# A change to a kernel

A Trainium2 kernel in Tile. Each change is traced through the code before it is run; then its result is given, and at the end why.

## The inputs

From the reference program:

~~~python
kernel_name = 'mk_adaln_d2_jaxref_r8_4f40ed'
~~~

The reference program's inputs, by name, type and shape:

~~~text
L0_attn_x: float32 [16, 512, 128]
L0_attn_w_attn: float32 [128, 384]
L0_attn_w_proj: float32 [128, 128]
L0_ffn_W_r: float32 [128, 128]
L0_ffn_W_k: float32 [128, 128]
L0_ffn_W_v: float32 [128, 128]
L0_ffn_mu_r: float32 [128]
L0_ffn_mu_k: float32 [128]
L0_c: float32 [16, 128]
L0_wmod: float32 [128, 768]
L1_attn_Wq: float32 [128, 128]
L1_attn_Wk: float32 [128, 128]
L1_attn_Wv: float32 [128, 128]
L1_attn_Wg: float32 [128, 128]
L1_attn_Wo: float32 [128, 128]
L1_attn_gn_w: float32 [128]
L1_attn_gn_b: float32 [128]
L1_ffn_Wqkv: float32 [384, 128]
L1_ffn_bqkv: float32 [384]
L1_ffn_Wo: float32 [128, 128]
L1_ffn_bo: float32 [128]
L1_ffn_g1: float32 [128]
L1_ffn_be1: float32 [128]
L1_ffn_g2: float32 [128]
L1_ffn_be2: float32 [128]
L1_ffn_Wg: float32 [8, 128]
L1_ffn_W1: float32 [8, 128, 512]
L1_ffn_b1: float32 [8, 512]
L1_ffn_W2: float32 [8, 512, 128]
L1_ffn_b2: float32 [8, 128]
L1_c: float32 [16, 128]
L1_wmod: float32 [128, 768]
~~~

## The kernel

This version passes the check below. Parts that the changes do not touch are left out, as marked.

~~~python
import math
from contextlib import ExitStack
import numpy as np
import concourse.bass as bass
import concourse.tile as tile
from concourse import mybir
from concourse._compat import with_exitstack
from concourse.masks import make_identity
F32 = mybir.dt.float32
BF16 = mybir.dt.bfloat16
U32, I32 = mybir.dt.uint32, mybir.dt.int32
AF = mybir.ActivationFunctionType
ALU = mybir.AluOpType
AX = mybir.AxisListType
P = 128
B, T, C = 16, 512, 128
NH, HD = 16, 8
MH, MD = 4, 32
NE, DF = 8, 512
NFC = DF // P
NBLK = 16
CH = 32
NCH = T // CH
NG = T // P
NC = P // CH
HV = HD + 1
RG, RH = 4, 4
GRP = 8
DUO = 2 * B
WIDTH = 4
NTILE = 4
NBANK = 6
NVAL, NATT = 3, 2
ND = P // DUO
LN_EPS = 1e-5
DEN_EPS = 1e-6
NEG = -1e30
TS = 2 * P
REGION = B * T + TS
SPARE = NE * REGION
FIRST, PICKS = 5, 2
NPAIR = (B * T // TS) - PICKS * (NBLK - FIRST + 1)
NSLOT = NPAIR + NE - 1
NPART = NPAIR * 2
R_X, R_ID, R_G, R_RES, R_END = np.cumsum([0, C, 1, C, C]).tolist()
E_W1, E_W2, E_B1, E_B2, E_END = np.cumsum([0, DF, DF, NFC, 1]).tolist()
NONE = 1 << 20
V_MUR, V_MUK, V_GNW, V_GNB, V_BQ, V_BK, V_BV, V_BO, V_G1, V_BE1, V_G2, V_BE2 = range(12)
NVEC = 12
NMOD = 7
NGATE = NMOD - 1
A_C0, A_WMOD0, A_ATTN, A_PROJ, A_R, A_K, A_V, A_END = np.cumsum(
    [0, B, 6 * C, 3 * C, C, C, C, C]
).tolist()
B_C1, B_WMOD1, B_Q, B_K, B_V, B_G, B_O, B_QKV, B_O2, B_GATE, B_END = np.cumsum(
    [0, B, 6 * C, C, C, C, C, C, 3 * C, C, NE]
).tolist()
(
    K_BLK, K_OWN, K_HEAD, K_CAUSAL, K_RANK, K_MASK, K_COS, K_SIN, K_TRI, K_TOK, K_SLOT, K_FILL, K_REG,
    K_NEXT, K_TIE, K_EXP, K_END,
) = np.cumsum(
    [0, P, RH * HV, RH, CH, NE, P, 2 * T, 2 * T, P, 4 * NBLK, NSLOT, NPART, NE, 2 * NE, 2 * NE, 2 * NE]
).tolist()
def constants():
    f32 = np.float32
    c = np.zeros((P, K_END), f32)
    r = np.arange(P)
    c[:, K_BLK : K_BLK + P] = r[:, None] // HD == r[None, :] // HD
    c[:, K_OWN : K_OWN + RH * HV] = r[:, None] % RH == np.arange(RH * HV)[None, :] // HV
    c[:, K_HEAD : K_HEAD + RH] = r[:, None] % RH == np.arange(RH)[None, :]
    c[:, K_CAUSAL : K_CAUSAL + CH] = r[:, None] % CH <= np.arange(CH)[None, :]
    c[:, K_RANK : K_RANK + NE] = NE - np.arange(NE, dtype=f32)
    same = r[:, None] % DUO // B == r[None, :] % DUO // B
    c[:, K_MASK : K_MASK + P] = np.where(same, f32(0.0), f32(NEG))
    time = np.arange(T).reshape(NC, NG, CH).transpose(1, 0, 2).ravel()
    inv_freq = f32(1.0) / f32(10000.0) ** (np.arange(0, HD, 2, dtype=f32) / f32(HD))
    freqs = inv_freq[r % (RH * HD) // RH % (HD // 2)][:, None] * time.astype(f32)[None, :]
    head = r // (RH * HD) * RH + r % RH
    gamma = 1.0 - 2.0 ** (-5.0 - head.astype(np.float64))
    decay = gamma[:, None] ** (time.astype(np.float64) - T // 2)[None, :]
    for a, by in enumerate((decay * HD**-0.5, 1.0 / decay)):
        c[:, K_COS + a * T : K_COS + (a + 1) * T] = np.cos(freqs) * by
        c[:, K_SIN + a * T : K_SIN + (a + 1) * T] = np.sin(freqs) * by
    c[:, K_TRI : K_TRI + P] = r[:, None] < r[None, :]
    group = np.arange(4 * NBLK)
    c[:, K_TOK : K_TOK + 4 * NBLK] = (r % B * T + r // B)[:, None] + GRP * group[None, :]
    c[:, K_SLOT : K_SLOT + NSLOT] = np.arange(NSLOT)
    c[:, K_FILL : K_FILL + NPART] = P * np.arange(NPART)
    place = np.arange(2 * NE)
    c[:, K_REG : K_REG + NE] = REGION * np.arange(NE)
    c[:, K_NEXT : K_NEXT + 2 * NE] = REGION * (place % NE) + TS * (place // NE)
    c[:, K_TIE : K_TIE + 2 * NE] = place / (2 * NE)
    c[:, K_EXP : K_EXP + 2 * NE] = place % NE
    return c
class Begun(list):
    pass
class Chain:
    def __init__(self, steps, ready, of=None):
        self.steps, self.ready, self.of, self.parts = steps, ready, of, 0
def queued(chains, apart, width):
    chains, whole, running, begin, free = iter(chains), [], [], 0.0, 0.0
    until = dict.fromkeys("PVAG", 0.0)
    while True:
        while len(whole) < width and (steps := next(chains, None)) is not None:
            chain = Chain(steps, max(begin, free))
            whole.append(chain)
            running.append(chain)
            begin = chain.ready + apart
        if not running:
            return
        first = min(running, key=lambda chain: chain.ready)
        took = next(first.steps, None)
        if took is None:
            running.remove(first)
            if first.of is None:
                assert first is whole.pop(0), "a chain's buffers are those of the one that ends first"
                free = first.ready
                continue
            if first.of is first:
                continue
            first.of.parts -= 1
            first.of.ready = max(first.of.ready, first.ready)
            if first.of.parts == 0:
                running.append(first.of)
            continue
        if isinstance(took, Begun):
            for steps in took:
                chain = Chain(steps, first.ready)
                chain.of = chain
                running.append(chain)
            continue
        if not isinstance(took, str):
            first.parts = len(took)
            running.remove(first)
            running += [Chain(steps, first.ready, first) for steps in took]
            continue
        for stage in took.split(";"):
            ends = [first.ready]
            for part in stage.split("|"):
                engine, us = part.lstrip("+")[0], float(part.lstrip("+")[1:])
                end = max(first.ready, until.get(engine, 0.0)) + us
                if engine in until:
                    until[engine] = end
                if part[0] != "+":
                    ends.append(end)
            first.ready = max(ends) + 0.1
@with_exitstack
def tile_adaln(ctx: ExitStack, tc: tile.TileContext, x, wa, wb, vec, wex, const, out):
    nc = tc.nc
    mm = nc.tensor.matmul
    tt, ts = nc.vector.tensor_tensor, nc.vector.tensor_scalar
    stt = nc.vector.scalar_tensor_tensor
    cp = ctx.enter_context(tc.tile_pool(name="const", bufs=1))
    dp = ctx.enter_context(tc.tile_pool(name="dram", bufs=1, space=bass.MemoryType.DRAM))
    res_rows = dp.tile([B * T, C], F32, name="res_rows")
    sorted_rows = dp.tile([SPARE + TS, R_END], F32, name="sorted_rows")
    h_rows = dp.tile([B * T, C], F32, name="h_rows")
    mod_rows = dp.tile([B, NMOD * C], F32, name="mod_rows")
    wa_sb = cp.tile([P, A_END], F32, name="wa_sb")
    vec_sb = cp.tile([P, NVEC], F32, name="vec_sb")
    con = cp.tile([P, K_END], F32, name="con")
    wb_sb = cp.tile([P, B_END], F32, name="wb_sb")
# ... lines 163 to 167 left out
    wk = blocks.enter_context(tc.tile_pool(name="work", bufs=1))
    rp = blocks.enter_context(tc.tile_pool(name="rec", bufs=1))
    p1 = blocks.enter_context(tc.tile_pool(name="ps1", bufs=1, space=bass.MemoryType.PSUM))
    def bank_at(n):
        return p1.tile([P, T], F32, tag=f"bank{n}", name="bank")
    turn = [0]
    def next_bank():
        turn[0] += 1
        return bank_at(turn[0] % NBANK)
    def own(b, shape, tag, bufs=1):
        return wk.tile(shape, F32, tag=f"{tag}{b % WIDTH}", name=tag, bufs=bufs)
    def of_set(a, shape, tag):
        return wk.tile(shape, F32, tag=f"{tag}_{a}", name=tag, bufs=1)
    def work(tag, b, bufs=1):
        return own(b, [P, T], tag, bufs)
    free_values, free_sets, free_scores = list(range(NVAL)), list(range(NATT)), [0]
    free_banks = list(range(NBANK))
    def taken(free):
        while not free:
            yield "D0.5"
        return free.pop(0)
    held = {}
    def banks(n):
        while len(free_banks) < n:
            yield "D0.5"
        got = []
        for _ in range(n):
            at = free_banks.pop(0)
            t = bank_at(at)
            held[id(t)] = (at, t)
            got.append(t)
        return got
    def bank():
        (t,) = yield from banks(1)
        return t
    def back(*tiles):
        for t in tiles:
            free_banks.append(held.pop(id(t))[0])
    def loaded(b):
        t = own(b, [P, NG, C], "x")
        nc.sync.dma_start(out=t, in_=x[b].rearrange("(g p) c -> p g c", p=P))
        return t
    X = {b: loaded(b) for b in range(WIDTH)}
    def wcol(sb, at, n=C):
        return sb[:, at : at + n]
    def v(i):
        return vec_sb[:, i : i + 1]
    def groups(t):
        return t.rearrange("p (g m) -> p g m", m=P)
    ident = cp.tile([P, P], F32, name="ident")
    make_identity(nc, ident)
    blk = wcol(con, K_BLK)
    own_head = wcol(con, K_OWN, RH * HV)
    causal = wcol(con, K_CAUSAL, CH)
    mask = wcol(con, K_MASK)
    lneps = cp.tile([P, 1], F32, name="lneps")
    nc.gpsimd.memset(lneps, LN_EPS)
    eps4 = cp.tile([P, NG], F32, name="eps4")
    nc.gpsimd.memset(eps4, LN_EPS)
    power = cp.tile([P, NG], F32, name="power")
    nc.gpsimd.memset(power, -0.5)
    avg = cp.tile([P, P], F32, name="avg")
    nc.gpsimd.memset(avg, 1.0 / C)
    cen = cp.tile([P, P], F32, name="cen")
    tt(cen, ident, avg, ALU.subtract)
    keep = rp.tile([P, RH * HV, NCH], F32, name="keep")
    nc.gpsimd.memset(keep, 1.0)
    nc.gpsimd.memset(keep[:, :, 0:1], 0.0)
    v_heads, v_chunks, states, values, v_rows = [], [], [], [], []
    for n in range(NVAL):
        t = rp.tile([P, NCH, RH, RG * HV], F32, name=f"v_heads{n}")
        nc.gpsimd.memset(t, 0.0)
        v_heads.append(t)
        t = rp.tile([P, NG, 2, NH * HV], F32, name=f"v_chunks{n}")
        nc.vector.memset(t, 0.0)
        v_chunks.append(t)
        t = rp.tile([P, NG, NH, HV], F32, name=f"values{n}")
        nc.gpsimd.memset(t, 1.0)
        values.append(t)
        v_rows.append(dp.tile([CH, NCH, NH * HV], F32, name=f"v_rows{n}"))
    for n in range(NATT):
        t = rp.tile([P, RG, RH * HV, NCH], F32, name=f"states{n}")
        nc.gpsimd.memset(t, 0.0)
        states.append(t)
    wrot = cp.tile([P, 2, P], F32, name="wrot")
    wqk = wcol(wb_sb, B_Q, 2 * C).rearrange("p (n d) -> p n d", d=RH * HD)
# ... lines 254 to 257 left out
    t_ps = next_bank()
    nc.tensor.transpose(t_ps[:, 0:C], wcol(wb_sb, B_V), ident)
    wvt = cp.tile([P, C], F32, name="wvt")
    nc.vector.tensor_copy(wvt, t_ps[:, 0:C])
    cen_h = cp.tile([P, P], F32, name="cen_h")
    ts(cen_h, blk, -1.0 / HD, None, ALU.mult)
    tt(cen_h, cen_h, ident, ALU.add)
    wv_ps = next_bank()
    mm(wv_ps[:, 0:C], lhsT=wvt, rhs=cen_h, start=True, stop=True)
    wv1 = cp.tile([P, C], F32, name="wv1")
    nc.vector.tensor_copy(wv1, wv_ps[:, 0:C])
    mu = vec_sb[:, V_MUR : V_MUK + 1]
    omu = cp.tile([P, 2], F32, name="omu")
    ts(omu, mu, -1.0, 1.0, ALU.mult, ALU.add)
    def modulation(sb, at_c, at_w, name):
        ct = sb[:, at_c : at_c + B]
        sg = cp.tile([P, B], F32, name=name + "_sg")
# ... lines 275 to 285 left out
        m = cp.tile([P, 6, B], F32, name=name)
# ... lines 287 to 289 left out
        for i in (2, 5):
            g = m[:, i, :]
            sign = cp.tile([P, B], F32, name=f"{name}_s{i}")
            ts(sign, g, 0.0, 2.0, ALU.is_ge, ALU.mult)
            ts(sign, sign, -1.0, None, ALU.add)
            size = cp.tile([P, B], F32, name=f"{name}_a{i}")
            stt(size, g, -1.0, g, ALU.mult, ALU.max)
            stt(g, size, 0.25, sign, ALU.max, ALU.mult)
        return m
    mod0 = modulation(wa_sb, A_C0, A_WMOD0, "mod0")
    mod1 = modulation(wb_sb, B_C1, B_WMOD1, "mod1")
    gbe2 = cp.tile([P, B], F32, name="gbe2")
    ts(gbe2, mod1[:, 5, :], v(V_BE2), None, ALU.mult)
    gg2 = cp.tile([P, B], F32, name="gg2")
# ... lines 304 to 306 left out
    for n0 in (0, 4):
        ps = next_bank()
        some = of_entry[n0 : n0 + 4]
        for n, m in enumerate(some):
            nc.tensor.transpose(ps[0:B, n * C : (n + 1) * C], m, ident)
        nc.vector.tensor_copy(
            mod_sb[:, n0 : n0 + len(some)].rearrange("s n c -> s (n c)"), ps[0:B, 0 : len(some) * C]
        )
    nc.sync.dma_start(out=mod_rows, in_=mod_sb.rearrange("s n c -> s (n c)"))
    gain = cp.tile([P, C], F32, name="gain")
    for n in range(GRP):
        nc.sync.dma_start(out=gain[n * B : (n + 1) * B], in_=mod_rows[:, NGATE * C :])
    wend = cp.tile([P, 3, C], F32, name="wend")
# ... lines 320 to 322 left out
    def apart(group, inst):
        tc.declare_no_dep(inst, group=group, reason="rows of different tokens")
        tc.add_to_no_dep_group(group, inst)
    def normed(b, xn):
        st = own(b, [P, NG, 6], "st")
        mv = own(b, [P, NG, 2], "mv")
        for g in range(NG):
            nc.vector.bn_stats(st[:, g, :], X[b][:, g, :])
        for g in range(NG):
            nc.vector.bn_aggr(mv[:, g, :], st[:, g, :])
        yield "V1.9"
        rs = own(b, [P, NG], "rs")
        nc.gpsimd.tensor_tensor(rs, mv[:, :, 1], eps4, ALU.add)
        nc.gpsimd.tensor_tensor(rs, rs, power, ALU.pow)
        yield "G1.3"
        for g in range(NG):
            ts(
                xn[:, g, :],
                X[b][:, g, :],
                mv[:, g, 0:1],
                rs[:, g : g + 1],
                ALU.subtract,
                ALU.mult,
            )
        yield "V1.5"
    def turned(xn, b, m, i, dst, parts):
        ps = yield from bank()
        for g in range(NG):
            nc.tensor.transpose(parts(ps)[:, g], xn[:, g, :], ident)
        yield "P0.9"
        nc.scalar.activation(
            dst, ps, AF.Identity, bias=m[:, i, b : b + 1], scale=m[:, i + 1, b : b + 1]
        )
        back(ps)
        yield "A0.8"
    def norm(b, m, i, dst, parts):
        xn = groups(work("q", b))
        yield from normed(b, xn)
        yield from turned(xn, b, m, i, dst, parts)
    by_time = res_rows.rearrange("(g p s) k -> s p g k", s=B, p=P)
    def gated_weights(b):
        w = own(b, [P, NMOD, C], "gated")
        nc.sync.dma_start(
            out=w[:, 0:NGATE].rearrange("p n c -> p (n c)"),
            in_=mod_rows[b : b + 1, 0 : NGATE * C].to_broadcast([P, NGATE * C]),
        )
        return w
    def closing_weights(b, w):
        nc.gpsimd.tensor_tensor(w[:, 0:3], w[:, 0:3], wend, ALU.mult)
    def spread(t):
        return t.rearrange("p (g c s) -> p c g s", g=NG, c=NC)
    def at_chunk(ch):
        return ch % NG * NC + ch // NG
    def by_token(ps, src, w):
        for g in range(NG):
            mm(
                groups(ps)[:, g, :],
                lhsT=groups(src)[:, g, :],
                rhs=w,
                start=True,
                stop=True,
            )
# ... lines 385 to 407 left out
    def masked(a, k):
        t = of_set(a, [P, NCH, RH, CH], "kh")
        for n in range(RH):
            nc.scalar.activation(
                t[:, :, n, :],
                k.rearrange("p (n s) -> p n s", s=CH),
                AF.Copy,
                scale=con[:, K_HEAD + n : K_HEAD + n + 1],
            )
        return t
    def attended(b, own_values, q, k):
        vh, vc = v_heads[own_values], v_chunks[own_values]
        own_set = yield from taken(free_sets)
        state, o_ps = states[own_set], []
        sc = of_set(own_set, [P, RG, T], "sc")
        def states_before():
            kt_ps = yield from bank()
            for g in range(NG):
                nc.tensor.transpose(groups(kt_ps)[:, g, :], groups(k)[:, g, :], ident)
            yield "P0.7"
            kt = work("h", b)
# ... lines 429 to 474 left out
        def within_chunks():
# ... lines 476 to 478 left out
            for rr in range(2):
# ... lines 480 to 496 left out
                yield "A1.2"
                yield from taken(free_scores)
                st_ps = p1.tile([P, 2, T], F32, tag="scores", name="scores", bufs=1)
                for r in range(2):
                    for n in range(NG):
                        nc.tensor.transpose(
                            groups(st_ps[:, r])[:, n], groups(sc[:, 2 * rr + r])[:, n], ident
                        )
                yield "P1.4"
# ... lines 506 to 510 left out
                )
                free_scores.append(0)
                yield "V1.2" if rr else "+V1.2"
            o_ps.extend((yield from banks(2)))
            for r in range(RG):
                for n in range(2):
                    for c, a in turns:
                        g = 2 * a + n
                        k0 = (n * RG + r) * RH * HV
                        mm(
                            o_ps[a][c * CH : (c + 1) * CH, k0 : k0 + RH * HV],
                            lhsT=groups(sc[:, r])[:, g, c * CH : (c + 1) * CH],
                            rhs=vh[:, g * NC + c, :, r * HV : (r + 1) * HV],
# ... lines 524 to 530 left out
        for n in range(2):
            for c, a in turns:
                ch = (2 * a + n) * NC + c
                if ch:
                    mm(
                        o_ps[a][c * CH : (c + 1) * CH, n * NH * HV : (n + 1) * NH * HV],
                        lhsT=q.rearrange("p (n s) -> p n s", s=CH)[:, at_chunk(ch)],
                        rhs=state[:, :, :, ch - 1].rearrange("p r j -> p (r j)"),
# ... lines 539 to 542 left out
            yield "P1.2"
        free_values.append(own_values)
        free_sets.append(own_set)
        return o_ps, [o[:, 0 : 2 * NH * HV].rearrange("p (n k) -> p n k", k=HV) for o in o_ps]
    def closed(b, y, w, finish):
        y_ps = yield from bank()
        for g in range(NG):
            nc.tensor.transpose(groups(y_ps)[:, g, :], groups(y)[:, g, :], ident)
        yield "P0.7"
        yt = work("h", b)
# ... lines 553 to 560 left out
    def linear_attention(b):
# ... lines 562 to 566 left out
        yield from norm(b, mod0, 0, h, spread)
        own_values = yield from taken(free_values)
        qk = []
        def queries_and_keys():
# ... lines 571 to 574 left out
            for a in range(2):
# ... lines 576 to 578 left out
                t = work("qk"[a], b)
                stt(t, qk_ps[a], 0.0, ex, ALU.max, ALU.add)
                back(qk_ps[a])
                qk.append(t)
                yield "A1.3;V0.8"
        yield [spread_values(b, h, wcol(wa_sb, A_ATTN + 2 * C), own_values), queries_and_keys()]
        closing_weights(b, w)
        o_ps, halves = yield from attended(b, own_values, *qk)
        y = work("ex", b)
        for a, o in enumerate(halves):
# ... lines 589 to 596 left out
            )
            back(o_ps[a])
            yield "V1.0"
        def finish(yt, y_ps):
            nc.scalar.copy(yt, y_ps)
            back(y_ps)
            yield "A0.6"
        yield from closed(b, y, w[:, 0], finish)
        return w
    def channel_mix(b, w):
# ... lines 607 to 613 left out
        for n, t in ((1, xk), (0, xr)):
            stt(t, late, omu[:, n : n + 1], hs, ALU.mult, ALU.add)
            yield "V0.7"
        k_ps, r_ps = yield from banks(2)
# ... lines 618 to 629 left out
        yield "P1.1"
        stt(th, th, 1.0, vp, ALU.add, ALU.mult)
        back(vp)
        yield "V0.8"
# ... lines 634 to 636 left out
    def retention(b, w):
        h = work("h", b)
        yield from norm(b, mod1, 0, h, spread)
        own_values = yield from taken(free_values)
        qk = []
        def queries_and_keys():
            for a in range(2):
# ... lines 644 to 652 left out
                nc.gpsimd.tensor_tensor(t, t, rot, ALU.add)
                qk.append(t)
                yield "G1.3" if a else "+G1.3"
        yield [spread_values(b, h, wv1, own_values), queries_and_keys()]
# ... lines 657 to 667 left out
        yield "A0.7"
        stt(gate, gate, 1.0, g_ps, ALU.add, ALU.mult)
        back(g_ps)
        yield "V0.8"
        o_ps, halves = yield from attended(b, own_values, *qk)
        y = work("ex", b)
        for a, o in enumerate(halves):
# ... lines 675 to 680 left out
            tt(yv, o[:, :, 0:HD], rd.unsqueeze(2).to_broadcast([P, 2 * NH, HD]), ALU.mult)
            back(o_ps[a])
            yield "A0.4;V0.4;A0.3;V0.6"
        def finish(yt, y_ps):
            nc.scalar.activation(yt, y_ps, AF.Identity, bias=v(V_GNB), scale=v(V_GNW))
            back(y_ps)
            yield "A0.8"
            tt(yt, yt, gate, ALU.mult)
            yield "V0.7"
        yield from closed(b, y, w[:, 2], finish)
    wg = cp.tile([P, NE], F32, name="wg")
    wgc = cp.tile([P, 2, NE], F32, name="wgc")
    tri = cp.tile([P, P], BF16, name="tri")
    ones = cp.tile([P, P], BF16, name="ones")
    nc.gpsimd.memset(ones, 1.0)
    CE = C + NE
    w_end = cp.tile([P, 2, CE], F32, name="w_end")
    b_end = cp.tile([P, CE], F32, name="b_end")
    def router_weights():
# ... lines 700 to 708 left out
            start=True,
            stop=True,
        )
        yield "P0.6"
        nc.vector.tensor_copy(wgc.rearrange("p a e -> p (a e)"), wg_ps[:, 0 : 2 * NE])
        back(wg_ps)
        yield "V0.2"
        nc.vector.tensor_copy(w_end[:, 0, 0:C], wcol(wb_sb, B_O2))
        nc.vector.tensor_copy(w_end[:, 1, 0:C], wcol(wb_sb, B_QKV + 2 * C))
        nc.vector.tensor_copy(w_end[:, 1, C:CE], wgc[:, 0, :])
        wo_ps, bo_ps = yield from banks(2)
        nc.tensor.transpose(wo_ps[:, 0:C], wcol(wb_sb, B_O2), ident)
        yield "P0.3|V0.8"
        nc.vector.tensor_copy(wvt, wo_ps[:, 0:C])
        yield "V0.3"
        mm(wo_ps[:, C:CE], lhsT=wvt, rhs=wgc[:, 0, :], start=True, stop=True)
        for at, n, rhs in ((0, C, ident), (C, NE, wgc[:, 0, :])):
            mm(
                bo_ps[:, at : at + n],
                lhsT=v(V_BO).to_broadcast([P, P]),
                rhs=rhs,
                start=True,
                stop=True,
            )
        yield "P1.2"
        nc.vector.tensor_copy(w_end[:, 0, C:CE], wo_ps[:, C:CE])
        nc.vector.tensor_copy(b_end, bo_ps[:, 0:CE])
        back(wo_ps, bo_ps)
        yield "V0.5"
    def both_layers(b):
        w = yield from linear_attention(b)
        yield from channel_mix(b, w)
        yield from retention(b, w)
        res, xn = work("ex", b), groups(work("q", b))
        nc.gpsimd.tensor_tensor(
            groups(res), X[b], w[:, 3].unsqueeze(1).to_broadcast([P, NG, C]), ALU.add
        )
        nc.sync.dma_start(out=by_time[b], in_=groups(res))
        yield from normed(b, xn)
        for n, op in ((4, ALU.mult), (5, ALU.add)):
            nc.gpsimd.tensor_tensor(xn, xn, w[:, n : n + 1].to_broadcast([P, NG, C]), op)
        nc.sync.dma_start(out=h_rows.rearrange("(g p s) c -> s p g c", s=B, p=P)[b], in_=xn)
        if b == WIDTH:
            yield from router_weights()
    queued((both_layers(b) for b in range(B)), 10.0, WIDTH)
    blocks.close()
    wk = ctx.enter_context(tc.tile_pool(name="work2", bufs=2))
    tp = ctx.enter_context(tc.tile_pool(name="tiles", bufs=1))
    p1 = ctx.enter_context(tc.tile_pool(name="ps1b", bufs=1, space=bass.MemoryType.PSUM))
    free_banks[:] = range(8)
    free_tiles = list(range(NTILE))
    def work(tag, bufs=2):
        return wk.tile([P, T], F32, tag=tag, name=tag, bufs=bufs)
    def small(shape, tag, dtype=F32, bufs=2):
        return wk.tile(shape, dtype, tag=tag, name=tag, bufs=bufs)
    def table(shape, name, dtype=F32):
        return wk.tile(shape, dtype, name=name, bufs=1)
    by_group = res_rows.rearrange("(g p) k -> p g k", p=P)
    h_group = h_rows.rearrange("(g p) c -> p g c", p=P)
    out_rows = out.rearrange("b t c -> (b t) c")
    cnt = table([P, NE, 5], "cnt")
    nc.vector.tensor_copy(cnt[:, :, 0], wcol(con, K_REG, NE))
    keep5 = table([P, NE, 5], "keep5")
    nc.gpsimd.memset(keep5, 1.0)
    nc.gpsimd.memset(keep5[:, :, 0:1], 0.0)
    blank = table([P, 2, R_END], "blank")
    nc.gpsimd.memset(blank, 0.0)
    nc.vector.memset(blank[:, :, R_ID:R_G].bitcast(U32), NONE)
    blank_rows = lambda at: sorted_rows[at].rearrange("(p a) k -> p a k", a=2)
    nc.sync.dma_start(out=blank_rows(slice(SPARE, SPARE + TS)), in_=blank)
    next_row = table([1, 2, NE], "next_row")
    nc.vector.tensor_copy(next_row.rearrange("p a e -> p (a e)"), con[0:1, K_NEXT : K_NEXT + 2 * NE])
    k_own, att_own, rows_of = [], [], []
    for n in range(2):
        t = wk.tile([P, 4 * ND, MH, DUO], F32, name=f"k_own{n}", bufs=1)
        nc.gpsimd.memset(t, 0.0)
        k_own.append(t)
        t = wk.tile([P, 4 * MH, ND, DUO], F32, name=f"att_own{n}", bufs=1)
        nc.vector.memset(t, 0.0)
        att_own.append(t)
    for n in range(3):
        t = wk.tile([P, 4, R_END], F32, name=f"rows{n}", bufs=1)
        nc.gpsimd.tensor_copy(t[:, :, R_G:R_RES], gain.unsqueeze(1).to_broadcast([P, 4, C]))
        rows_of.append(t)
    def duos(t):
        return t.rearrange("p (n m) -> p n m", m=DUO)
    def halves(ps):
        return [t[:, 0 : 2 * CE].rearrange("p (g k) -> p g k", k=CE) for t in ps]
    def attention(i):
        res = wk.tile([P, 4, CE], F32, tag="res", name="res", bufs=7)
        nc.sync.dma_start(out=res[:, :, 0:C], in_=h_group[:, 4 * i : 4 * i + 4])
        yield "D3.0"
        h_ps = yield from bank()
        for g in range(4):
            nc.tensor.transpose(groups(h_ps)[:, g, :], res[:, g, 0:C], ident)
        yield "P0.7"
        h = work("hb", 3)
        nc.scalar.copy(h, h_ps)
        back(h_ps)
        nc.gpsimd.tensor_tensor(
            res[:, :, 0:C], res[:, :, 0:C], b_end[:, 0:C].unsqueeze(1).to_broadcast([P, 4, C]), ALU.add
# ... lines 810 to 838 left out
        vt = wk.tile([P, 4, CE], F32, tag="vt", name="vt", bufs=3)
# ... lines 840 to 857 left out
        sc = work("sc")
        stt(
            groups(sc),
            groups(s_ps),
# ... lines 862 to 874 left out
        nc.scalar.activation(sc, sc, AF.Exp)
        yield "A0.7"
        tot = small([P, MH * 4], "tot")
        nc.vector.tensor_reduce(tot, duos(sc), AX.X, ALU.add)
        nc.vector.reciprocal(tot, tot)
        yield "V1.0"
        nc.gpsimd.tensor_tensor(
            duos(sc), duos(sc), tot.unsqueeze(2).to_broadcast([P, MH * 4, DUO]), ALU.mult
        )
        yield "G1.1"
        att = work("att")
        nc.vector.transpose(att, sc)
        yield "V0.7"
        for d in range(ND):
            rows = slice(d * DUO, (d + 1) * DUO)
            nc.scalar.copy(ao[rows, :, d], duos(att)[rows])
        yield "A2.6"
        ot_ps = yield from bank()
        for g in range(4):
            for n in range(MH):
                mm(
                    ot_ps[n * MD : (n + 1) * MD, g * P : (g + 1) * P],
                    lhsT=vt[:, g, n * MD : (n + 1) * MD],
                    rhs=ao[:, g * MH + n].rearrange("p d m -> p (d m)"),
                    start=True,
                    stop=True,
                )
        yield "P1.7"
        o = work("o")
        nc.scalar.activation(o, ot_ps, AF.Identity, bias=v(V_BV))
        back(ot_ps)
        yield "A0.7"
        pr_ps = yield from banks(2)
        for g in range(4):
            mm(
                halves(pr_ps)[g // 2][:, g % 2],
                lhsT=groups(o)[:, g],
                rhs=w_end[:, 0],
                start=True,
                stop=True,
            )
        yield "P1.2"
        for a, t in enumerate(halves(pr_ps)):
            both = slice(2 * a, 2 * a + 2)
            tt(res[:, both], t, res[:, both], ALU.add)
        back(*pr_ps)
        yield "V0.9"
        return res
    counted, scattered, chosen = [], [], []
    def route(i, r):
        row = rows_of[i % 3]
        nc.sync.dma_start(out=row[:, :, R_RES:R_END], in_=by_group[:, 4 * i : 4 * i + 4])
        st = small([P, 4, 6], "r_st")
        mv = small([P, 4, 2], "r_mv")
        for g in range(4):
            nc.vector.bn_stats(st[:, g, :], r[:, g, 0:C])
        for g in range(4):
            nc.vector.bn_aggr(mv[:, g, :], st[:, g, :])
        yield "V1.8"
        rs = small([P, 4], "r_rs")
        nc.gpsimd.tensor_tensor(rs, mv[:, :, 1], eps4, ALU.add)
        nc.gpsimd.tensor_tensor(rs, rs, power, ALU.pow)
        yield "G1.3"
        off = small([P, 4], "r_off")
        stt(off, mv[:, :, 0], -1.0, rs, ALU.mult, ALU.mult)
        yield "V0.2"
        for g in range(4):
            nc.scalar.activation(
                row[:, g, R_X:R_ID],
                r[:, g, 0:C],
                AF.Identity,
                bias=off[:, g : g + 1],
                scale=rs[:, g : g + 1],
            )
        eq = small([P, 4, NE], "eq")
        nc.vector.tensor_tensor(
            eq,
            r[:, :, C:],
            rs.unsqueeze(2).to_broadcast([P, 4, NE]),
            ALU.mult,
        )
        nc.vector.tensor_tensor(
            eq, eq, wgc[:, 1, :].unsqueeze(1).to_broadcast([P, 4, NE]), ALU.add
        )
        top = small([P, 4], "top4")
        nc.vector.tensor_reduce(top, eq, AX.X, ALU.max)
        yield "A1.6|V0.6"
        nc.vector.tensor_tensor(
            eq, eq, top.unsqueeze(2).to_broadcast([P, 4, NE]), ALU.is_equal
        )
        nc.vector.tensor_tensor(
            eq, eq, wcol(con, K_RANK, NE).unsqueeze(1).to_broadcast([P, 4, NE]), ALU.mult
        )
        first, hot = small([P, 4], "first"), small([P, 4, NE], "hot", BF16)
        nc.vector.tensor_reduce(first, eq, AX.X, ALU.max)
        yield "V0.6"
        nc.vector.tensor_tensor(
            hot, eq, first.unsqueeze(2).to_broadcast([P, 4, NE]), ALU.is_equal
        )
        nc.vector.tensor_copy(row[:, :, R_ID].bitcast(U32), con[:, K_TOK + 4 * i : K_TOK + 4 * i + 4])
        yield "V0.4"
        pos_ps = yield from bank()
        hot_f = hot.rearrange("p g e -> p (g e)")
        mm(pos_ps[:, 0 : 4 * NE], lhsT=tri, rhs=hot_f, start=True, stop=True)
        mm(pos_ps[:, 4 * NE : 8 * NE], lhsT=ones, rhs=hot_f, start=True, stop=True)
        yield "P0.3"
        nc.vector.tensor_copy(
            cnt[:, :, 1:5], pos_ps[:, 4 * NE : 8 * NE].rearrange("p (g e) -> p e g", e=NE)
        )
        cum = small([P, NE, 5], "cum", bufs=4)
        nc.vector.tensor_tensor_scan(
            cum.rearrange("p e g -> p (e g)"),
            keep5.rearrange("p e g -> p (e g)"),
            cnt.rearrange("p e g -> p (e g)"),
            0.0,
            ALU.mult,
            ALU.add,
        )
        nc.vector.tensor_copy(cnt[:, :, 0], cum[:, :, 4])
        counted.append(i)
        yield "V0.9"
        pos = small([P, 4, NE], "pos")
        nc.vector.tensor_tensor(
            pos,
            pos_ps[:, 0 : 4 * NE].rearrange("p (g e) -> p g e", e=NE),
            cum[:, :, 0:4].rearrange("p e g -> p g e"),
            ALU.add,
        )
        back(pos_ps)
        nc.vector.tensor_tensor(pos, pos, hot, ALU.mult)
        to = small([P, 4], "to")
        nc.vector.tensor_reduce(to, pos, AX.X, ALU.add)
        idx = small([P, 4], "idx", U32, bufs=4)
        nc.vector.tensor_copy(idx, to)
        yield "V0.7"
        for g in range(4):
            put = nc.gpsimd.indirect_dma_start(
                out=sorted_rows,
                out_offset=bass.IndirectOffsetOnAxis(ap=idx[:, g : g + 1], axis=0),
                in_=row[:, g],
                in_offset=None,
            )
            apart("rows", put.ins)
            yield "G1.2"
        scattered.append(i)
        return cum[:, :, 4]
    def whole_tiles(upto):
        key = small([1, 2, NE], "key")
        tt(key, upto[0:1].unsqueeze(1).to_broadcast([1, 2, NE]), next_row, ALU.subtract)
        key_f = key.rearrange("p a e -> p (a e)")
        tt(key_f, key_f, con[0:1, K_TIE : K_TIE + 2 * NE], ALU.subtract)
        best = small([1, 8], "best")
        nc.vector.max(out=best, in_=key_f)
        pick = small([1, PICKS, 2 * NE], "pick")
        tt(
            pick,
            key_f.unsqueeze(1).to_broadcast([1, PICKS, 2 * NE]),
            best[:, 0:PICKS].unsqueeze(2).to_broadcast([1, PICKS, 2 * NE]),
            ALU.is_equal,
        )
        both = small([1, 2, PICKS, 2 * NE], "both")
        for n, by in enumerate((next_row.rearrange("p a e -> p (a e)"), con[0:1, K_EXP : K_EXP + 2 * NE])):
            tt(both[:, n], pick, by.unsqueeze(1).to_broadcast([1, PICKS, 2 * NE]), ALU.mult)
        sums = small([1, 2 * PICKS], "sums")
        nc.vector.tensor_reduce(sums, both.rearrange("p n j k -> p (n j) k"), AX.X, ALU.add)
        picked = small([1, 2, PICKS], "picked", I32, bufs=4)
        nc.vector.tensor_copy(picked.rearrange("p n j -> p (n j)"), sums)
        used = small([1, NE], "used")
        nc.vector.tensor_reduce(used, pick.rearrange("p j (a e) -> p e j a", e=NE), AX.XY, ALU.add)
        stt(
            next_row,
            used.unsqueeze(1).to_broadcast([1, 2, NE]),
            float(TS),
            next_row,
            ALU.mult,
            ALU.add,
        )
        return picked
    def slots(upto):
        at = next_row[:, 0]
# ... lines 1055 to 1076 left out
        for a in range(2):
            stt(base[:, a], start[:, a * NE : (a + 1) * NE], -float(P), at, ALU.mult, ALU.add)
        stt(base[:, 1], halves_of[:, 0], float(P), base[:, 1], ALU.mult, ALU.add)
        slot_n = con[0:1, K_SLOT : K_SLOT + NSLOT]
        unit = table([1, NSLOT], "unit")
        most = table([1, 1], "most")
        ts(most, upto_part[:, NE - 1 : NE], 0.5, float(NPAIR), ALU.mult, ALU.min)
        stt(unit, slot_n, most, slot_n, ALU.min, ALU.add)
        def all_slots(t):
            return t.unsqueeze(1).to_broadcast([1, NSLOT, 2 * NE])
        units = unit.unsqueeze(2).to_broadcast([1, NSLOT, 2 * NE])
        ind, tmp = table([1, NSLOT, 2 * NE], "ind"), table([1, 2, NSLOT, 2 * NE], "tmp")
        tt(ind, all_slots(start), units, ALU.is_le)
        tt(tmp[:, 0], all_slots(upto_part), units, ALU.is_gt)
        tt(ind, ind, tmp[:, 0], ALU.mult)
        stt(tmp[:, 0], units, float(P), all_slots(base.rearrange("p a e -> p (a e)")), ALU.mult, ALU.add)
        ts(tmp[:, 0], tmp[:, 0], -float(SPARE), None, ALU.add)
        tt(tmp[:, 0], tmp[:, 0], ind, ALU.mult)
        tt(tmp[:, 1], all_slots(con[0:1, K_EXP : K_EXP + 2 * NE]), ind, ALU.mult)
        sums = table([1, 2, NSLOT], "slot_sums")
        nc.vector.tensor_reduce(
            sums.rearrange("p n s -> p (n s)"), tmp.rearrange("p n s k -> p (n s) k"), AX.X, ALU.add
        )
        ts(sums[:, 0], sums[:, 0], float(SPARE), None, ALU.add)
        picked = table([1, 2, NSLOT], "slot_picked", I32)
        nc.vector.tensor_copy(picked, sums)
        return picked
    def expert_tile(picked, at, parts):
        n = parts * P
        yield from taken(free_tiles)
        row = nc.sync.value_load(picked[0:1, 0, at : at + 1], min_val=0, max_val=SPARE)
        e = nc.sync.value_load(picked[0:1, 1, at : at + 1], min_val=0, max_val=NE - 1)
        w = tp.tile([P, E_END], F32, tag="w", name="w", bufs=NTILE)
        nc.sync.dma_start(out=w, in_=wex[bass.ds(e, 1)].rearrange("a p k -> p (a k)"))
        x_in = tp.tile([P, 2, R_END], F32, tag="x_in", name="x_in", bufs=NTILE)
        got = nc.sync.dma_start(
            out=x_in[:, 0:parts],
            in_=sorted_rows[bass.ds(row, n)].rearrange("(p a) k -> p a k", a=parts),
        )
        tc.add_to_no_dep_group("rows", got.ins)
        yield "D4.0"
        x_ps = yield from bank()
        for a in range(parts):
            nc.tensor.transpose(x_ps[:, a * P : (a + 1) * P], x_in[:, a, R_X:R_ID], ident)
        yield "P0.4"
        y = tp.tile([P, TS], F32, tag="y", name="y", bufs=NTILE)[:, 0:n]
        nc.scalar.activation(y, x_ps[:, 0:n], AF.Identity, bias=v(V_BE1), scale=v(V_G1))
        back(x_ps)
        yield "A0.6"
        hid = []
        h_ps = yield from banks(2)
        for d in range(2):
            for f in range(2 * d, 2 * d + 2):
                mm(
                    h_ps[d][:, f % 2 * n : (f % 2 + 1) * n],
                    lhsT=w[:, E_W1 + f * P : E_W1 + (f + 1) * P],
                    rhs=y,
                    start=True,
                    stop=True,
                )
            yield "P1.0"
        for f in range(NFC):
            d, part = f // 2, slice(f % 2 * n, (f % 2 + 1) * n)
            if f % 2 == 0:
                hid.append(tp.tile([P, 2 * TS], F32, tag=f"hid{d}", name="hid", bufs=2))
            b1 = w[:, E_B1 + f : E_B1 + f + 1]
            if d:
                nc.scalar.activation(hid[d][:, part], h_ps[d][:, part], AF.Relu, bias=b1)
            else:
                ts(hid[d][:, part], h_ps[d][:, part], b1, 0.0, ALU.add, ALU.max)
        back(*h_ps)
        yield "V0.7|A0.8"
        o_ps = yield from bank()
        for f in range(NFC):
            mm(
                o_ps[:, 0:n],
                lhsT=w[:, E_W2 + f * C : E_W2 + (f + 1) * C],
                rhs=hid[f // 2][:, f % 2 * n : (f % 2 + 1) * n],
                start=f == 0,
                stop=f == NFC - 1,
            )
        yield "P1.9"
        acc = tp.tile([P, TS], F32, tag="acc", name="acc", bufs=2)[:, 0:n]
        stt(acc, o_ps[:, 0:n], w[:, E_B2:E_END], y, ALU.add, ALU.add)
        back(o_ps)
        yield "V0.5"
        a_ps = yield from bank()
        for a in range(parts):
            nc.tensor.transpose(a_ps[:, a * P : (a + 1) * P], acc[:, a * P : (a + 1) * P], ident)
        yield "P0.4"
        st = tp.tile([P, 2, 6], F32, tag="l_st", name="l_st", bufs=3)
        mv = tp.tile([P, 2, 2], F32, tag="l_mv", name="l_mv", bufs=3)
        for a in range(parts):
            nc.vector.bn_stats(st[:, a, :], a_ps[:, a * C : (a + 1) * C])
        for a in range(parts):
            nc.vector.bn_aggr(mv[:, a, :], st[:, a, :])
        yield "V0.9"
        rs = tp.tile([P, 2], F32, tag="l_rs", name="l_rs", bufs=3)[:, 0:parts]
        nc.gpsimd.tensor_tensor(rs, mv[:, 0:parts, 1], eps4[:, 0:parts], ALU.add)
        nc.gpsimd.tensor_tensor(rs, rs, power[:, 0:parts], ALU.pow)
        yield "G1.3"
        off = tp.tile([P, 2], F32, tag="l_off", name="l_off", bufs=3)[:, 0:parts]
        stt(off, mv[:, 0:parts, 0], -1.0, rs, ALU.mult, ALU.mult)
        yield "V0.2"
        z = tp.tile([P, 2, C], F32, tag="z", name="z", bufs=NTILE)[:, 0:parts]
        for a in range(parts):
            nc.scalar.activation(
                z[:, a],
                a_ps[:, a * P : (a + 1) * P],
                AF.Identity,
                bias=off[:, a : a + 1],
                scale=rs[:, a : a + 1],
            )
        back(a_ps)
        yield "A0.8"
        tt(z, z, x_in[:, 0:parts, R_G:R_RES], ALU.mult)
        tt(z, z, x_in[:, 0:parts, R_RES:R_END], ALU.add)
        yield "V0.9"
        for a in range(parts):
            sent = nc.gpsimd.indirect_dma_start(
                out=out_rows,
                out_offset=bass.IndirectOffsetOnAxis(
                    ap=x_in[:, a, R_ID:R_G].bitcast(U32), axis=0
                ),
                in_=z[:, a],
                in_offset=None,
                bounds_check=B * T - 1,
                oob_is_err=False,
            )
            apart("out", sent.ins)
        free_tiles.append(0)
        yield "G2.2"
    def last_tiles(upto):
        ends = table([1, NE], "ends", I32)
        nc.vector.tensor_copy(ends, upto[0:1])
        for e in range(NE):
            end = nc.sync.value_load(ends[0:1, e : e + 1], min_val=0, max_val=SPARE - TS)
            put = nc.sync.dma_start(out=blank_rows(bass.ds(end, TS)), in_=blank)
            apart("rows", put.ins)
        picked = slots(upto)
        yield "V4.0"
        yield Begun(expert_tile(picked, s, 2 if s < NPAIR else 1) for s in range(NSLOT))
    def attend_and_route(i):
        r = yield from attention(i)
        upto = yield from route(i, r)
        n = counted.index(i) + 1
        while len(chosen) < n - 1 or not set(counted[:n]) <= set(scattered):
            yield "D0.5"
        chosen.append(i)
        if n >= FIRST:
            picked = whole_tiles(upto)
            yield "V1.0"
            yield Begun(expert_tile(picked, at, 2) for at in range(PICKS))
        if n == NBLK:
            yield from last_tiles(upto)
    queued((attend_and_route(i) for i in range(NBLK)), 14.0, 7)
def kernel(**inputs):
    import concourse.bacc as bacc
    from concourse.bass_utils import run_bass_kernel_spmd
    a = {name: np.asarray(value) for name, value in inputs.items()}
    def packed(*columns):
        return np.ascontiguousarray(np.concatenate(columns, axis=1))
    natural = np.arange(C).reshape(RG, RH, HD)
    by_i = natural.transpose(0, 2, 1).ravel()
    by_head = natural.transpose(1, 0, 2).ravel()
    wa = packed(
        a["L0_c"].T,
        a["L0_wmod"],
        a["L0_attn_w_attn"][:, :C][:, by_i],
        a["L0_attn_w_attn"][:, C : 2 * C][:, by_i],
        a["L0_attn_w_attn"][:, 2 * C :][:, by_head],
        a["L0_attn_w_proj"],
        a["L0_ffn_W_r"].T,
        a["L0_ffn_W_k"].T,
        a["L0_ffn_W_v"].T,
    )
    wb = packed(
        a["L1_c"].T,
        a["L1_wmod"],
        a["L1_attn_Wq"].T[:, by_i],
        a["L1_attn_Wk"].T[:, by_i],
        a["L1_attn_Wv"].T[:, by_head],
        a["L1_attn_Wg"].T,
        a["L1_attn_Wo"].T,
        a["L1_ffn_Wqkv"].T,
        a["L1_ffn_Wo"].T,
        a["L1_ffn_Wg"].T,
    )
    vec = packed(
        *(
            a[name].reshape(-1, C).T
            for name in (
                "L0_ffn_mu_r",
                "L0_ffn_mu_k",
                "L1_attn_gn_w",
                "L1_attn_gn_b",
                "L1_ffn_bqkv",
                "L1_ffn_bo",
                "L1_ffn_g1",
                "L1_ffn_be1",
                "L1_ffn_g2",
                "L1_ffn_be2",
            )
        )
    )
    experts = np.ascontiguousarray(
# ... lines 1283 to 1301 left out
    args = [
        nc.dram_tensor(
# ... lines 1304 to 1307 left out
    args.append(nc.dram_tensor("out_x", (B, T, C), F32, kind="ExternalOutput").ap())
# ... lines 1309 to 1315 left out
~~~

## The check

Each version is built for the chip and then run in the instruction-level simulator with its race detector on. The run must end, and the outputs must be finite and agree with the reference within bounds. A version can fail by a data race, a semaphore race, a deadlock, NaN or inf, wrong values, a read of memory that it has not written, or a refusal by the build. The simulator fills memory that was never written with NaN and refuses most reads of bytes that still belong to an earlier tile. Tile gives a tile its slot at its first write; tiles of one tag take their slots in the order in which the code first writes them, while other ready work may be reordered; a deadlock over slots is found when the kernel is built.

## Change 1, to the kernel above

~~~diff
--- before.py
+++ after.py
@@ -28,7 +28,7 @@
 GRP = 8
 DUO = 2 * B
 WIDTH = 4
-NTILE = 4
+NTILE = 6
 NBANK = 6
 NVAL, NATT = 3, 2
 ND = P // DUO
@@ -973,6 +973,8 @@
         )
         nc.vector.tensor_copy(row[:, :, R_ID].bitcast(U32), con[:, K_TOK + 4 * i : K_TOK + 4 * i + 4])
         yield "V0.4"
+        while len(counted) < i:
+            yield "D0.5"
         pos_ps = yield from bank()
         hot_f = hot.rearrange("p g e -> p (g e)")
         mm(pos_ps[:, 0 : 4 * NE], lhsT=tri, rhs=hot_f, start=True, stop=True)
@@ -1219,17 +1221,17 @@
     def attend_and_route(i):
         r = yield from attention(i)
         upto = yield from route(i, r)
-        n = counted.index(i) + 1
-        while len(chosen) < n - 1 or not set(counted[:n]) <= set(scattered):
+        while len(chosen) < i or not set(range(i)) <= set(scattered):
             yield "D0.5"
         chosen.append(i)
+        n = i + 1
         if n >= FIRST:
             picked = whole_tiles(upto)
             yield "V1.0"
             yield Begun(expert_tile(picked, at, 2) for at in range(PICKS))
         if n == NBLK:
             yield from last_tiles(upto)
-    queued((attend_and_route(i) for i in range(NBLK)), 14.0, 7)
+    queued((attend_and_route(i) for i in range(NBLK)), 8.0, 7)
 def kernel(**inputs):
     import concourse.bacc as bacc
     from concourse.bass_utils import run_bass_kernel_spmd
~~~

### Trace

1. Hunks in order.
- `NTILE` 4 to 6: sizes `free_tiles` and the `bufs` of tags `w`, `x_in`, `y`, `z` in pool `tp`.
- New loop `while len(counted) < i` in `route`, before `pos_ps = yield from bank()`: moves the trace position of the `cnt` update.
- `attend_and_route`: `n` becomes `i + 1`; the wait becomes `len(chosen) < i or not set(range(i)) <= set(scattered)`. It gates `whole_tiles`, `next_row`, `expert_tile` and `last_tiles`.
- `queued` spacing 14.0 to 8.0: chains start closer, width stays 7.

2. Space for `NTILE`, per partition and slot: `w` 1029×4 = 4116 B, `x_in` 2×385×4 = 3080 B, `y` 1024 B, `z` 1024 B; sum 9244 B, two more slots 18488 B. Does it fit? `blocks.close()` precedes `tp`, and `blocks` holds the first-phase pools `work`, `rec` and `ps1`; part of `attention` is in left-out lines, so no total can be formed. Among the printed second-phase tiles: `con` about 2700 floats (11 KiB), `wb_sb` 1944 floats, `res` 7×2176 B, `k_own`/`att_own` 4×8 KiB, `rows` 3×6160 B, `tp` about 65 KiB. These alone stay under the roughly 208 KiB usable; the other printed tiles are not counted here.

3. Holders of `w`, `x_in`, `y`, `z`: `taken(free_tiles)` admits six, with six slots each; `free_tiles.append(0)` follows the last reader of `x_in` and `z`. These counts match.

4. Short tags with six tiles running: `hid0`/`hid1` and `acc` have `bufs=2`, `l_st`, `l_mv`, `l_rs`, `l_off` have 3. `hid` is written while holding two banks, then `back(*h_ps)`, then `o_ps = yield from bank()`, and its readers are the `E_W2` matmuls. Can a third `hid` write be traced before the first one's readers? With 8 banks and more competitors, tile A can wait for a bank while B and C write `hid`. C's write then waits on A's matmuls into a bank that may be one C released, whose reader is C's stalled write. That is a slot cycle, possible but dependent on the timing model; `free_banks.pop(0)` takes the oldest bank first.

5. The count gate: chain 0 passes at once, chain i passes once i chains have run `counted.append`. Chain i+1 needs i+1 entries, so it follows chain i's append: `counted` is 0,1,…,15 in order and `n = i + 1` equals the old `counted.index(i) + 1`. No bank is held during this wait. `hot` (`bufs=2`) is held: chain i+2 may write `hot` before chain i's matmuls only if two chains pile up. `row = rows_of[i % 3]` is a fixed tile: chain i+3's DMA into `R_RES:R_END` traced before chain i's scatter would give wrong rows. Chain i+3 starts at least 24 model units later, and `route` steps sum to about 14, so that needs heavy stalling.

6. The choice gate: old form required `counted[:n]`, which includes i; new form requires 0..i−1. Is i itself scattered? `route` runs `scattered.append(i)` before `return cum[:, :, 4]`, so it is in the list already. At i=15, `chosen` holds 15 entries and 0..14 are scattered, so `last_tiles` runs last. Picks occur for i=4..15, twelve blocks, matching `NBLK - FIRST + 1` = 12 in `NPAIR` = 32−24 = 8. The Python-level deadlock question closes: chain i waits only on lower chains.

7. The `"rows"` group. `apart` calls `declare_no_dep` on a scatter against every member traced so far, and `expert_tile` adds its read `got` to that group. A scatter traced after a read is therefore unordered with it. Do they touch the same rows? `whole_tiles` picks the two largest `key = upto − next_row`. A read of rows not yet filled races later scatters. The picks depend only on `upto` after n blocks and on earlier picks. Count order is now 0..15; the passing order came from `counted.index`, and with 14.0 spacing and the `whole.pop(0)` assertion it was most likely the same, giving the same picks. Reads traced after scatters of blocks 0..i keep their dependency, as `got` itself declares nothing.

8. Delay of `got`: `picked` has `bufs=4`, and is read by `value_load` only after `taken(free_tiles)`. Production of two tiles per block at closer spacing can build a backlog; a fifth `picked` write would wait on loads of a tile traced later. Those loads are traced only after `taken(free_tiles)`, so behind the tokens that tiles already traced give back. `taken` is polled, not first-come, so an old tile may starve while `whole_tiles` of block i+4 writes `picked` on VectorE, yet the sync loads need no later VectorE work unless starvation is long. Six tiles shorten the backlog.

9. Assertion `first is whole.pop(0)`: chains end after `chosen.append` in index order, with a `V1.0` step after; chain i+1 polls in 0.6 steps, and ends after i on VectorE's `until`. For i<4 there is no such step, chain i ends at once after its append. This holds.

10. Weighing: with counts in index order the choice gate is logically equal to the old one, space appears to fit, and no fault is certain. The riskiest item is the third `hid` write under `bufs=2` with bank contention, bounded by `back(*h_ps)` directly after the writes and oldest-first banks; a slot deadlock ranks first among failures, `rows_of` overwrite second. The forecast is a pass.

Verdict before the run: it passes the check (chance of passing: 60 in 100).

### Result

The version deadlocked.

~~~text
DeadlockException: Deadlock detected!
Tile hid_13739 (needed by I-13740, InstTensorScalarPtr from kernel.py::1148) is waiting for a slot of tag 'hid0' of pool 'tiles' (bufs=2); all of that tag's slots are held by hid_13587, hid_13601.
Tile hid_13742 (needed by I-13743, InstActivation from kernel.py::1146) is waiting for a slot of tag 'hid1' of pool 'tiles' (bufs=2); all of that tag's slots are held by hid_13590, hid_13604.
Tile w_14125 (needed by I-14126, InstDMACopy from kernel.py::1112) is waiting for a slot of tag 'w' (without tag= or offset=, a tile's tag is its name) of pool 'tiles' (bufs=6); all of that tag's slots are held by w_13168, w_13190, w_13314, w_13336, w_13661, w_13726.
Tile bank_13745 (needed by I-13746, InstMatmult from kernel.py::1122) is waiting for a slot of tag 'bank0' of pool 'ps1b' (bufs=1); all of that tag's slots are held by bank_13565.
Tile bank_13748 (needed by I-13749, InstMatmult from kernel.py::1153) is waiting for a slot of tag 'bank6' of pool 'ps1b' (bufs=1); all of that tag's slots are held by bank_13566.
Tile bank_13797 (needed by I-13798, InstMatmult from kernel.py::1153) is waiting for a slot of tag 'bank4' of pool 'ps1b' (bufs=1); all of that tag's slots are held by bank_13608.
If the tiles on a line above must be live at the same time, raise bufs= for their tag or give some of them another tag.
  line 1311, in kernel: with tile.TileContext(nc) as tc:
~~~

## Trying a fix

Step 4 found it: hid_13739 and hid_13742 need slots held by earlier tiles, while the output matmuls I-13749 and I-13798 (line 1153) wait for bank6 and bank4. NTILE = 6 admits too many; a limit of two must cover hid and acc, without much extra space.

~~~diff
--- before.py
+++ after.py
@@ -758,4 +758,5 @@
     free_banks[:] = range(8)
     free_tiles = list(range(NTILE))
+    free_hid = list(range(2))
     def work(tag, bufs=2):
         return wk.tile([P, T], F32, tag=tag, name=tag, bufs=bufs)
@@ -923,4 +924,6 @@
     counted, scattered, chosen = [], [], []
     def route(i, r):
+        while not set(range(i - 2)) <= set(scattered):
+            yield "D0.5"
         row = rows_of[i % 3]
         nc.sync.dma_start(out=row[:, :, R_RES:R_END], in_=by_group[:, 4 * i : 4 * i + 4])
@@ -966,5 +969,5 @@
             eq, eq, wcol(con, K_RANK, NE).unsqueeze(1).to_broadcast([P, 4, NE]), ALU.mult
         )
-        first, hot = small([P, 4], "first"), small([P, 4, NE], "hot", BF16)
+        first, hot = small([P, 4], "first"), small([P, 4, NE], "hot", BF16, bufs=3)
         nc.vector.tensor_reduce(first, eq, AX.X, ALU.max)
         yield "V0.6"
@@ -1040,5 +1043,5 @@
         sums = small([1, 2 * PICKS], "sums")
         nc.vector.tensor_reduce(sums, both.rearrange("p n j k -> p (n j) k"), AX.X, ALU.add)
-        picked = small([1, 2, PICKS], "picked", I32, bufs=4)
+        picked = small([1, 2, PICKS], "picked", I32, bufs=NBLK)
         nc.vector.tensor_copy(picked.rearrange("p n j -> p (n j)"), sums)
         used = small([1, NE], "used")
@@ -1126,4 +1129,5 @@
         back(x_ps)
         yield "A0.6"
+        yield from taken(free_hid)
         hid = []
         h_ps = yield from banks(2)
@@ -1166,7 +1170,8 @@
         for a in range(parts):
             nc.tensor.transpose(a_ps[:, a * P : (a + 1) * P], acc[:, a * P : (a + 1) * P], ident)
+        free_hid.append(0)
         yield "P0.4"
-        st = tp.tile([P, 2, 6], F32, tag="l_st", name="l_st", bufs=3)
-        mv = tp.tile([P, 2, 2], F32, tag="l_mv", name="l_mv", bufs=3)
+        st = tp.tile([P, 2, 6], F32, tag="l_st", name="l_st", bufs=NTILE)
+        mv = tp.tile([P, 2, 2], F32, tag="l_mv", name="l_mv", bufs=NTILE)
         for a in range(parts):
             nc.vector.bn_stats(st[:, a, :], a_ps[:, a * C : (a + 1) * C])
@@ -1174,9 +1179,9 @@
             nc.vector.bn_aggr(mv[:, a, :], st[:, a, :])
         yield "V0.9"
-        rs = tp.tile([P, 2], F32, tag="l_rs", name="l_rs", bufs=3)[:, 0:parts]
+        rs = tp.tile([P, 2], F32, tag="l_rs", name="l_rs", bufs=NTILE)[:, 0:parts]
         nc.gpsimd.tensor_tensor(rs, mv[:, 0:parts, 1], eps4[:, 0:parts], ALU.add)
         nc.gpsimd.tensor_tensor(rs, rs, power[:, 0:parts], ALU.pow)
         yield "G1.3"
-        off = tp.tile([P, 2], F32, tag="l_off", name="l_off", bufs=3)[:, 0:parts]
+        off = tp.tile([P, 2], F32, tag="l_off", name="l_off", bufs=NTILE)[:, 0:parts]
         stt(off, mv[:, 0:parts, 0], -1.0, rs, ALU.mult, ALU.mult)
         yield "V0.2"
~~~

A third tile now takes its hid and acc slots only after the readers of an earlier tile are in the code, and it waits for them without a bank. The row guard waits only on lower blocks. The raised small tags, picked among them, cost roughly 1 KiB per partition. What remains is the total with six tile slots, which rests on left-out lines, and a short tag in the left-out part of attention under closer spacing. Chance of passing: 73 in 100.

The patched version passed the check.

The run confirms that the patched order of slots can be built; no hunk was run alone, and no chip ran it. The patch cures the fault by a limit: at any point of the trace at most two tiles are between `h_ps` and the `a_ps` transposes. "must cover hid and acc" is too strong: more slots would also serve, given space. `o = work("o")`, two slots, is likewise held across `banks(2)` in `attention` and is left unmended; that no cycle formed there rests on the trace order, and other tags of `attention` are in left-out lines.

## Why change 1 failed

A slot frees only after its holder's readers run. If the readers of every slot's holder wait for banks that blocked writes of the same tag must first read, none of them can go on. The rule comes from the message and from the order of `back(*h_ps)` and `bank()`. The original kernel has the same lines; four tiles and spacing 14.0 gave a trace order that avoided the cycle, and no token enforced it.

On a chip. The build stops while the instructions are being ordered, so no program exists and nothing reaches a chip.

The trace in hindsight. Step 4 described this cycle, then left it as "possible but dependent on the timing model". Step 10 closed it wrongly: "bounded by `back(*h_ps)` directly after the writes and oldest-first banks". `back` only appends to a Python list while tracing; the bank stays held until its readers execute, so this early return lets the cycle form. Oldest-first bounds nothing once `free_banks` is empty: a chain polling in `o_ps = yield from bank()` can be given a bank that was returned only just before.

The printed code showed six admitted tiles, two `hid` slots, no free list for `hid`, and a blocking `bank()` between its write and its readers, with up to seven routing chains sharing the 8 banks. No line closed that, so step 10 should have left the cycle open and weighed it more heavily in the forecast. The printed lines alone do not fix the trace order that forms it.

Step 5's "24 model units later" bounds chain starts only, not waits at the new count gate. The patched version adds a guard on `scattered` for this; no run showed whether the rows were ever overwritten.

To carry over. When a change raises the number of chains in flight, check every tag whose `bufs` stays below that number. If a blocking wait for a bank lies between the tile's write and its last reader and no token limits the holders to the slots, a slot deadlock is possible. It forms when the trace order lets in one writer too many and gives the readers of every slot's holder banks that blocked writes of the tag must first read; unless something in the code rules that order out, a pass rests on the order alone.
